# Ordering of the Pool constant and operand fills against the sync-queue writes of the softmax maxima rows in a macaron block (FFN, 16-head attention, FFN)

A Trainium2 kernel in raw Bass, reviewed for correctness before it was run.

## The reference

~~~python
import numpy as np
import jax
import jax.numpy as jnp
def _softmax(x, axis=-1):
    return jax.nn.softmax(x, axis=axis)
def _gelu(x):
    return jax.nn.gelu(x, approximate=True)
def _silu(x):
    return jax.nn.silu(x)
def _sigmoid(x):
    return jax.nn.sigmoid(x)
def _layernorm(x, axis=-1, eps=1e-05):
    m = jnp.mean(x, axis=axis, keepdims=True)
    v = jnp.var(x, axis=axis, keepdims=True)
    return (x - m) / jnp.sqrt(v + eps)
def _scatter_add(tgt, idx, src, axis=0):
    return tgt.at[idx].add(src)
def _segment_sum(src, seg, n):
    return jax.ops.segment_sum(src, seg, n)
kernel_name = 'mk_macaron_d1_jaxref_r8_3cca5e'
def setup_inputs(seed: int=0):
    np.random.seed(seed)
    _w = jnp.asarray
    def _L0_attn_setup():
        import jax, jax.numpy as jnp
        import numpy as np
        N_HEAD = 16
        D_K = 64
        D_V = 64
        EMBED = 128
        BATCH = 4
        SEQ = 256
        key = jax.random.key(seed)
        ks = jax.random.split(key, 12)
        s = lambda d: 1.0 / np.sqrt(d)
        u = lambda k, shape, d: jax.random.uniform(k, shape, jnp.float32, -s(d), s(d))
        return {'z': jax.random.normal(ks[0], (BATCH, SEQ, EMBED), jnp.float32), 'wq': u(ks[1], (EMBED, D_K), D_K), 'wk': u(ks[2], (EMBED, D_K), D_K), 'wv': u(ks[3], (EMBED, D_V), D_V), 'fcq_w': u(ks[4], (D_K, N_HEAD * D_K), D_K), 'fcq_b': u(ks[5], (N_HEAD * D_K,), N_HEAD * D_K), 'fck_w': u(ks[6], (D_K, N_HEAD * D_K), D_K), 'fck_b': u(ks[7], (N_HEAD * D_K,), N_HEAD * D_K), 'fcv_w': u(ks[8], (D_V, N_HEAD * D_V), D_V), 'fcv_b': u(ks[9], (N_HEAD * D_V,), N_HEAD * D_V), 'fco_w': u(ks[10], (N_HEAD * D_V, EMBED), EMBED), 'fco_b': u(ks[11], (EMBED,), EMBED)}
    _L0_attn_in = _L0_attn_setup()
    def _L0_ffn_setup():
        import jax, jax.numpy as jnp
        import numpy as np
        DIM = 128
        HIDDEN = 384
        SCALE = 1.0 / 127.0
        def _dequant(w_int, dtype):
            return w_int.astype(dtype) * jnp.asarray(SCALE, dtype)
        key = jax.random.key(seed)
        k_x, k_g, k_u, k_d = jax.random.split(key, 4)
        x = jax.random.normal(k_x, (4, 256, DIM), dtype=jnp.float32)
        w_gate = jax.random.randint(k_g, (HIDDEN, DIM), -127, 128, dtype=jnp.int32)
        w_up = jax.random.randint(k_u, (HIDDEN, DIM), -127, 128, dtype=jnp.int32)
        w_down = jax.random.randint(k_d, (DIM, HIDDEN), -127, 128, dtype=jnp.int32)
        return {'x': x, 'w_gate': w_gate, 'w_up': w_up, 'w_down': w_down}
    _L0_ffn_in = _L0_ffn_setup()
    _d = {'L0_attn_z': _L0_attn_in['z'], 'L0_attn_wq': _L0_attn_in['wq'], 'L0_attn_wk': _L0_attn_in['wk'], 'L0_attn_wv': _L0_attn_in['wv'], 'L0_attn_fcq_w': _L0_attn_in['fcq_w'], 'L0_attn_fcq_b': _L0_attn_in['fcq_b'], 'L0_attn_fck_w': _L0_attn_in['fck_w'], 'L0_attn_fck_b': _L0_attn_in['fck_b'], 'L0_attn_fcv_w': _L0_attn_in['fcv_w'], 'L0_attn_fcv_b': _L0_attn_in['fcv_b'], 'L0_attn_fco_w': _L0_attn_in['fco_w'], 'L0_attn_fco_b': _L0_attn_in['fco_b'], 'L0_ffn_w_gate': _L0_ffn_in['w_gate'], 'L0_ffn_w_up': _L0_ffn_in['w_up'], 'L0_ffn_w_down': _L0_ffn_in['w_down']}
    _x0 = _d['L0_attn_z']
    _d['L0_attn_z'] = jax.random.normal(jax.random.fold_in(jax.random.key(seed), 1), (1, 2048, 128), dtype=_x0.dtype)
    del _x0
    return _d
def reference(L0_attn_z, L0_attn_wq, L0_attn_wk, L0_attn_wv, L0_attn_fcq_w, L0_attn_fcq_b, L0_attn_fck_w, L0_attn_fck_b, L0_attn_fcv_w, L0_attn_fcv_b, L0_attn_fco_w, L0_attn_fco_b, L0_ffn_w_gate, L0_ffn_w_up, L0_ffn_w_down):
    def _L0_attn_ref(z, wq, wk, wv, fcq_w, fcq_b, fck_w, fck_b, fcv_w, fcv_b, fco_w, fco_b):
        import jax, jax.numpy as jnp
        import numpy as np
        N_HEAD = 16
        D_K = 64
        D_V = 64
        EMBED = 128
        BATCH = 4
        SEQ = 256
        b, n, _ = z.shape
        scale = jnp.sqrt(jnp.float32(D_K))
        q = z @ wq @ fcq_w + fcq_b
        k = z @ wk @ fck_w + fck_b
        v = z @ wv @ fcv_w + fcv_b
        q = q.reshape(b, n, N_HEAD, D_K)
        k = k.reshape(b, n, N_HEAD, D_K)
        v = v.reshape(b, n, N_HEAD, D_V)
        scores = jnp.einsum('bihd,bjhd->bhij', q, k) / scale
        attn = jax.nn.softmax(scores, axis=-1)
        out = jnp.einsum('bhij,bjhd->bihd', attn, v)
        out = out.reshape(b, n, N_HEAD * D_V)
        return out @ fco_w + fco_b
    def _L0_ffn_ref(x, w_gate, w_up, w_down):
        import jax, jax.numpy as jnp
        import numpy as np
        DIM = 128
        HIDDEN = 384
        SCALE = 1.0 / 127.0
        def _dequant(w_int, dtype):
            return w_int.astype(dtype) * jnp.asarray(SCALE, dtype)
        wg = _dequant(w_gate, x.dtype)
        wu = _dequant(w_up, x.dtype)
        wd = _dequant(w_down, x.dtype)
        gate = jnp.einsum('bsd,hd->bsh', x, wg)
        up = jnp.einsum('bsd,hd->bsh', x, wu)
        h = jax.nn.silu(gate) * up
        return jnp.einsum('bsh,dh->bsd', h, wd)
    x = L0_attn_z
    x = x + 0.5 * _L0_ffn_ref(_layernorm(x, axis=-1), L0_ffn_w_gate, L0_ffn_w_up, L0_ffn_w_down)
    x = x + _L0_attn_ref(_layernorm(x, axis=-1), L0_attn_wq, L0_attn_wk, L0_attn_wv, L0_attn_fcq_w, L0_attn_fcq_b, L0_attn_fck_w, L0_attn_fck_b, L0_attn_fcv_w, L0_attn_fcv_b, L0_attn_fco_w, L0_attn_fco_b)
    x = x + 0.5 * _L0_ffn_ref(_layernorm(x, axis=-1), L0_ffn_w_gate, L0_ffn_w_up, L0_ffn_w_down)
    return x
_drawn_inputs = setup_inputs
def setup_inputs(seed=0):
    import zlib
    import numpy as np
    out = dict(_drawn_inputs(seed))
    spreads = {}
    factors = {'L0_attn_wq': 8.0,
     'L0_attn_wk': 8.0,
     'L0_attn_wv': 8.0,
     'L0_attn_fcq_w': 8.0,
     'L0_attn_fcq_b': 8.0,
     'L0_attn_fck_w': 8.0,
     'L0_attn_fck_b': 200.0,
     'L0_attn_fcv_w': 8.0,
     'L0_attn_fcv_b': 64.0,
     'L0_attn_fco_w': 8.0,
     'L0_attn_fco_b': 200.0}
    for name, (base, spread) in spreads.items():
        noise = np.random.default_rng([zlib.crc32(name.encode()), seed]).standard_normal(out[name].shape)
        drawn = base * np.exp(spread * noise) if base else spread * noise
        out[name] = jnp.asarray(drawn.astype(out[name].dtype))
    for name, factor in factors.items():
        out[name] = (out[name] * factor).astype(out[name].dtype)
    return out
~~~

## The kernel before

This version failed with a data race:

~~~text
RaceCondition: Single-core race (core 0)
WRITE(QL0) without proper synchronization with prior op WRITE(QL0) which is Pool instruction #11, but this WRITE is only synchronized with Pool instructions through #7. The current op is SDMA packets on HWDGE queue of SP (qSPDynamicHW) engines 0,1 (#10 on engine 0).
Prior Instruction I-142 :  PL Memset wait:S[const_ready]>=5 out=[dt.float32@QL0_set+131072:[[2048, 64], [1, 2048]]] mode=Const constant=0  update:S[const_ready]++1
Current Instruction I-63 :  SP DMACopy wait:S[nm_rows_ready]>=1 out=[dt.float32@QL0_set+131072:[[2048, 2], [128, 4], [1, 128]]] in=[dt.float32@nm_rows_set:[[128, 8], [1, 1], [1, 128]]] queue=qSPDynamicHW mode=Copy oob_is_err=True cce_op=AluOpType.bypass single_packet=False ant_dge_precooked=False  update:S[nm_written]+=16
~~~

~~~python
from contextlib import ExitStack
import concourse.bass as bass
from concourse import mybir
F32 = mybir.dt.float32
F32R = mybir.dt.float32r
F16 = mybir.dt.float16
I32 = mybir.dt.int32
ALU = mybir.AluOpType
ACT = mybir.ActivationFunctionType
AXX = mybir.AxisListType.X
P = 128
SEQ, EMBED, HIDDEN = 2048, 128, 384
HEADS, DK = 16, 64
EPS = 1e-5
SCALE = 1.0 / 127.0
T_RANGE = 4096.0
TILES = SEQ // P
QB = 512
NQB = SEQ // QB
TPB = QB // P
KPS = 2
SPB = TILES // KPS
HC = HIDDEN // P
G_ALL = HEADS * NQB
STEPS = G_ALL * SPB
AHEAD = 2
LAG = 3
PAIR = 2 * NQB * SPB
FIRST = 6
ROUNDS = HEADS // 2 - 1
RING = 4
FFN_ORDER = [("T", 0), ("T", 1), ("H", 0), ("T", 2), ("H", 1), ("D", 0), ("T", 3), ("H", 2), ("D", 1),
             ("H", 3), ("D", 2), ("D", 3)]
def side_jobs(t):
    g, j = divmod(t, SPB)
    h, b = divmod(g, NQB)
    jobs = []
    if j == 1 and g + 1 < G_ALL:
        jobs.append(("maxima", g + 1, 0))
    if j % 2 == 0 and h + 1 < HEADS and b < 2:
        jobs.append(("k" if b == 0 else "q", h + 1, j // 2))
    if j == 3 and g >= 1:
        jobs.append(("sums", g - 1, 0))
    if j == 5 and g >= 1:
        jobs.append(("out", g - 1, 0))
    return jobs
def has_scores(t):
    return t < STEPS
def has_product(t):
    return LAG <= t < STEPS + LAG
def has_maxima(t):
    return t < STEPS - AHEAD * SPB
SIDE_PER_PAIR = sum(len(side_jobs(PAIR + t)) for t in range(PAIR))
CHAIN_PER_PAIR = 2 * (NQB + NQB) + 2 * (2 * NQB)
class Turn:
    def __init__(self, local, turn, absolute):
        self.local = local
        self.turn = turn
        self.absolute = absolute
    def value(self, n, per_pair):
        return n if self.turn is None else self.turn * per_pair + n
    def t(self, offset=0):
        return self.value(self.local + offset, PAIR)
def run_steps(engine, step):
    for n in range(FIRST):
        step(Turn(n, None, n))
    with engine.Fori(0, ROUNDS) as turn:
        for n in range(FIRST, FIRST + PAIR):
            step(Turn(n, turn, n + PAIR))
    for n in range(ROUNDS * PAIR + FIRST, STEPS + SPB):
        step(Turn(n, None, n))
class Count:
    def __init__(self, per_pair):
        self.n = 0
        self.per_pair = per_pair
        self.entered = None
    def add(self, at):
        if at.turn is not None and self.entered is None:
            self.entered = self.n
        if at.turn is None and self.entered is not None:
            assert self.n == self.entered + self.per_pair, (self.n, self.entered, self.per_pair)
            self.n = self.entered + ROUNDS * self.per_pair
            self.entered = None
        self.n += 1
    def value(self, at, n=None):
        return at.value(self.n if n is None else n, self.per_pair)
def build(nc, z, wq, wk, wv, fcq_w, fcq_b, fck_w, fck_b, fcv_w, fcv_b, fco_w, fco_b, w_gate, w_up, w_down,
          out):
    ctx = ExitStack()
    with ctx:
        def sb(name, shape, dt=F32):
            return ctx.enter_context(nc.sbuf_tensor(name, shape, dt))
        def sem(name):
            return ctx.enter_context(nc.semaphore(name))
        X = sb("X", [P, TILES, EMBED])
        XN = sb("XN", [P, TILES, EMBED])
        XT = sb("XT", [P, SEQ])
        OUT = XN
        stats = sb("stats", [P, TILES, 6])
        meanvar = sb("meanvar", [P, TILES, 2])
        std = sb("std", [P, TILES])
        rstd = sb("rstd", [P, TILES])
        ident = sb("ident", [P, P])
        ones = sb("ones", [P, P])
        ones16 = sb("ones16", [P, 32], F16)
        quarter = sb("quarter", [P, 2])
        epsc = sb("epsc", [P, 1])
        w_int = sb("w_int", [P, 3, HIDDEN], I32)
        w_deq = sb("w_deq", [P, 3, HIDDEN])
        w_t = sb("w_t", [P, 3, HIDDEN])
        work = sb("work", [P, 2 * HC * QB])
        hT = work[:, :].rearrange("p (r c q) -> p r c q", r=2, c=HC)
        Pf = work[:, 0:2 * KPS * QB].rearrange("p (r n) -> p r n", r=2)
        sg = sb("sg", [P, 2, QB])
        w_in = sb("w_in", [P, 3, 2, DK])
        fqk = sb("fqk", [P, 2 * HEADS * DK])
        fq, fk = (fqk[:, i * HEADS * DK:(i + 1) * HEADS * DK].rearrange("p (h d) -> p h d", h=HEADS)
                  for i in range(2))
        Pl = fqk[:, :].bitcast(F16).rearrange("p (r n) -> p r n", r=RING)
        fv = sb("fv", [DK, HEADS * DK])
        fvT = sb("fvT", [P, HEADS // 2, 2, DK])
        fo_u = sb("fo_u", [P, HEADS // 2 * EMBED])
        fo = fo_u[:, :].rearrange("p (c e) -> p c e", e=EMBED)
        U, sums = fo_u[:, 0:QB], fo_u[:, QB:2 * QB]
        b_rows = sb("b_rows", [HEADS, 4, DK])
        bv_rows = sb("bv_rows", [HEADS // 2, P])
        bo_row = sb("bo_row", [1, EMBED])
        bqk = sb("bqk", [P, HEADS, 2])
        bh = sb("bh", [P, 2])
        bv = sb("bv", [P, HEADS // 2])
        W4 = sb("W4", [P, HEADS, 4, DK], F32R)
        Wh = sb("Wh", [P, 4, 2, DK], F32R)
        TQ = sb("TQ", [P, SEQ], F32R)
        TK = sb("TK", [P, SEQ], F32R)
        TV = sb("TV", [P, SEQ])
        TT = sb("TT", [P, TILES, 2, DK], F16)
        amax = sb("amax", [P, 1])
        asafe = sb("asafe", [P, 1])
        arec = sb("arec", [P, 1])
        ascale = sb("ascale", [P, 1])
        aback = sb("aback", [P, 1])
        GG = sb("GG", [P, HEADS * EMBED])
        bout = sb("bout", [P, EMBED])
        KK = [sb(f"KK{i}", [P, SEQ], F32R) for i in range(2)]
        K1 = [sb(f"K1{i}", [P, SEQ], F32R) for i in range(2)]
        QQ = [sb(f"QQ{i}", [P, SEQ], F32R) for i in range(2)]
        QL = [sb(f"QL{i}", [P, SEQ], F32R) for i in range(2)]
        pm = sb("pm", [P, 2, TPB, TILES // TPB])
        nmax = sb("nmax", [P, TPB])
        nm_parts = sb("nm_parts", [P, 2, TPB])
        nm_rows = sb("nm_rows", [2 * TPB, P])
        Ph = sb("Ph", [P, RING, KPS * QB], F16)
        rsum = sb("rsum", [P, TPB])
        banks = ctx.enter_context(nc.psum_tensor("banks", [P, 8, QB], F32))
        S = [banks[:, 0:2, :], banks[:, 2:4, :]]
        MB, SIDE, UB, SUMB = (banks[:, i, :] for i in range(4, 8))
        gate_banks = [banks[:, 0, :], banks[:, 1, :]]
        up_banks = [banks[:, 2, :], banks[:, 3, :]]
        gen_banks = [banks[:, i, :] for i in range(4, 8)]
        x_in = [sem(f"x_in{i}") for i in range(NQB)]
        wffn_in, watt_in, wfc_in = sem("wffn_in"), sem("watt_in"), sem("wfc_in")
        const_ready = sem("const_ready")
        dve_chain = sem("dve_chain")
        deq_ready = sem("deq_ready")
        stats_ready, std_ready, xn_ready = sem("stats_ready"), sem("std_ready"), sem("xn_ready")
        gen_full, gen_free = sem("gen_full"), sem("gen_free")
        gate_full, silu_ready = sem("gate_full"), sem("silu_ready")
        up_full, h_ready = sem("up_full"), sem("h_ready")
        tv_ready, bout_ready, x_biased = sem("tv_ready"), sem("bout_ready"), sem("x_biased")
        first_max_full, first_max_free = sem("first_max_full"), sem("first_max_free")
        scores_ready, exp_done, lo_ready, product_done = (
            sem("scores_ready"), sem("exp_done"), sem("lo_ready"), sem("product_done"))
        max_full, max_free = sem("max_full"), sem("max_free")
        side_full, side_free = sem("side_full"), sem("side_free")
        u_free = sem("u_free")
        nm_ready, nm_rows_ready, nm_written = sem("nm_ready"), sem("nm_rows_ready"), sem("nm_written")
        dve_loop = sem("dve_loop")
        weights_ready = sem("weights_ready")
        out_ready, stored = sem("out_ready"), sem("stored")
        W_FILLS = 5
        FFN_FILLS = 2 * NQB
        block = ctx.enter_context(nc.Block())
        def write_maxima_rows(sp, g, count):
            sp.wait_ge(nm_rows_ready, count)
            ql = QL[g // NQB % 2]
            b = g % NQB
            sp.dma_start(ql[DK:DK + 2, QB * b:QB * (b + 1)].bitcast(F32), nm_rows[:, :]).then_inc(nm_written, 16)
        def n_of(at, g):
            return g if at.turn is None else g - 2 * NQB
        def head_of(at, h):
            return h if at.turn is None else at.turn * 2 + (h - 2)
        def stage_weights(head):
            own = bass.ds(head, 1)
            for twice in range(2):
                nc.vector.tensor_copy(Wh[:, :, twice, :],
                                      W4[:, own, :, :].bitcast(F32).rearrange("p o a d -> p (o a) d"))
            return nc.vector.tensor_copy(bh[:, :], bqk[:, own, :].rearrange("p o a -> p (o a)"))
        def evacuate_k(h, b, full, link_):
            own = slice(QB * b, QB * (b + 1))
            kk, k1 = KK[h % 2], K1[h % 2]
            nc.vector.tensor_scalar(k1[0:DK, own], full[0:DK, :], bh[0:DK, 1:2], None, ALU.add)
            link_(nc.vector.tensor_scalar(kk[:, own], full, bh[:, 1:2], None, ALU.add))
            return nc.vector.scalar_tensor_tensor(kk[DK:P, own], full[DK:P, :], bh[DK:P, 1:2],
                                                  kk[DK:P, own].bitcast(F32), ALU.add, ALU.subtract)
        def evacuate_q(h, b, full, link_):
            own = slice(QB * b, QB * (b + 1))
            qq, ql = QQ[h % 2], QL[h % 2]
            link_(nc.vector.tensor_scalar(qq[:, own], full, bh[:, 0:1], None, ALU.add))
            return nc.vector.scalar_tensor_tensor(ql[0:DK, own], full[0:DK, :], bh[0:DK, 0:1],
                                                  qq[0:DK, own].bitcast(F32), ALU.add, ALU.subtract)
        def negate_maxima(g, link_):
            link_(nc.vector.tensor_reduce(nmax[:, :], pm[:, g % 2, :, :], AXX, ALU.max, negate=True))
            link_(nc.vector.tensor_copy(nm_parts[:, 0, :].bitcast(F32R), nmax[:, :]))
            return nc.vector.tensor_tensor(nm_parts[:, 1, :].bitcast(F32R), nmax[:, :], nm_parts[:, 0, :],
                                           ALU.subtract)
        @block.sync
        def _(sp):
            z_view = z.rearrange("o (b t p) d -> b p (o t) d", p=P, t=TPB)
            for b in range(NQB):
                sp.dma_start(X[:, TPB * b:TPB * (b + 1), :], z_view[b]).then_inc(x_in[b], 16)
            for i, w in enumerate((wq, wk, wv)):
                for twice in range(2):
                    sp.dma_start(w_in[:, i, twice, :], w).then_inc(watt_in, 16)
            for g in range(1):
                write_maxima_rows(sp, g, g + 1)
            with sp.Fori(0, ROUNDS) as turn:
                for g in range(1, 1 + 2 * NQB):
                    write_maxima_rows(sp, g, turn * (2 * NQB) + (g + 1))
            for g in range(1 + ROUNDS * 2 * NQB, G_ALL):
                write_maxima_rows(sp, g, g + 1)
            out_view = out.rearrange("o (b t p) d -> b p (o t) d", p=P, t=TPB)
            for b in range(NQB):
                sp.wait_ge(out_ready, b + 1)
                sp.dma_start(out_view[b], OUT[:, TPB * b:TPB * (b + 1), :]).then_inc(stored, 16)
            sp.wait_ge(stored, 16 * NQB)
        @block.gpsimd
        def _(pool):
            def fill(ins, n):
                ins.then_inc(const_ready, 1)
                pool.wait_ge(const_ready, n)
            fill(nc.gpsimd.memset(ident[:, :], 0.0), 1)
            fill(nc.gpsimd.affine_select(out=ident[:, :], in_=ident[:, :], compare_op=ALU.not_equal, fill=1.0,
                                         base=0, pattern=[[-1, P]], channel_multiplier=1), 2)
            fill(nc.gpsimd.memset(ones[:, :], 1.0), 3)
            fill(nc.gpsimd.memset(ones16[:, :], 1.0), 4)
            fill(nc.gpsimd.memset(quarter[:, :], 1.0 / 32.0), 5)
            for i in range(2):
                fill(nc.gpsimd.memset(QL[i][DK:P, :].bitcast(F32), 0.0), 6 + 3 * i)
                fill(nc.gpsimd.memset(K1[i][DK:P, :].bitcast(F32), 0.0), 7 + 3 * i)
                fill(nc.gpsimd.memset(K1[i][DK:DK + 2, :].bitcast(F32), 1.0), 8 + 3 * i)
            pool.wait_ge(bout_ready, 1)
            pool.wait_ge(xn_ready, 2 * NQB)
            for t in range(TILES):
                nc.gpsimd.tensor_tensor(X[:, t, :], X[:, t, :], bout[:, :], ALU.add).then_inc(x_biased, 1)
            def step(at):
                t = at.absolute
                if not has_scores(t):
                    return
                pool.wait_ge(exp_done, at.t(1))
                if t >= RING:
                    pool.wait_ge(product_done, at.t(1 - RING))
                nc.gpsimd.tensor_tensor(Pl[:, t % RING, :], Pf[:, t % 2, :], Ph[:, t % RING, :],
                                        ALU.subtract).then_inc(lo_ready, 1)
            run_steps(nc.gpsimd, step)
        @block.scalar
        def _(act):
            for i, w in enumerate((w_gate, w_up)):
                act.dma_start(w_int[:, i, :].rearrange("p (c d) -> p c d", c=HC),
                              w.rearrange("(c p) d -> p c d", p=P)).then_inc(wffn_in, 16)
            act.dma_start(w_int[:, 2, :], w_down).then_inc(wffn_in, 16)
            for rows, w in ((b_rows[:, 0, :], fcq_b), (b_rows[:, 1, :], fcq_b),
                            (b_rows[:, 2, :], fck_b), (b_rows[:, 3, :], fck_b)):
                act.dma_start(rows, w.rearrange("(h d) -> h d", d=DK)).then_inc(wfc_in, 16)
            act.dma_start(bv_rows[:, :], fcv_b.rearrange("(h d) -> h d", d=P)).then_inc(wfc_in, 16)
            act.dma_start(bo_row[:, :], fco_b.rearrange("(o d) -> o d", o=1)).then_inc(wfc_in, 16)
            act.dma_start(fv[:, :], fcv_w).then_inc(wfc_in, 16)
            act.dma_start(fo[:, :, :], fco_w.rearrange("(c p) e -> p c e", p=P)).then_inc(wfc_in, 16)
            for f, w in ((fq, fcq_w), (fk, fck_w)):
                for half in range(2):
                    act.dma_start(f[DK * half:DK * (half + 1), :, :].rearrange("p h d -> p (h d)"),
                                  w).then_inc(wfc_in, 16)
            def layer_norm(n):
                act.wait_ge(stats_ready, n + 1)
                nc.scalar.activation(std[:, :], meanvar[:, :, 1], ACT.Sqrt, bias=epsc[:, :]).then_inc(std_ready, 1)
            def ffn(n):
                for b in range(NQB):
                    for c in range(HC):
                        k = (n * NQB + b) * HC + c
                        act.wait_ge(gate_full, k + 1)
                        if k >= 2:
                            act.wait_ge(h_ready, k - 1)
                        nc.scalar.activation(sg[:, k % 2, :], gate_banks[k % 2], ACT.Silu).then_inc(silu_ready, 1)
            layer_norm(0)
            ffn(0)
            layer_norm(1)
            def step(at):
                t = at.absolute
                if not has_scores(t):
                    return
                act.wait_ge(scores_ready, at.t(1))
                if t >= RING:
                    act.wait_ge(product_done, at.t(1 - RING))
                scores = S[t % 2]
                nc.scalar.activation(Ph[:, t % RING, :].rearrange("p (k q) -> p k q", k=KPS), scores, ACT.Exp)
                if t >= 2:
                    act.wait_ge(lo_ready, at.t(-1))
                nc.scalar.activation(Pf[:, t % 2, :].rearrange("p (k q) -> p k q", k=KPS), scores,
                                     ACT.Exp).then_inc(exp_done, 1)
            run_steps(nc.scalar, step)
            layer_norm(2)
            ffn(1)
        @block.vector
        def _(dve):
            chained = [0]
            gen = [0]
            def link(ins):
                chained[0] += 1
                ins.then_inc(dve_chain, 1)
                dve.wait_ge(dve_chain, chained[0])
            def take():
                gen[0] += 1
                dve.wait_ge(gen_full, gen[0])
                return gen_banks[(gen[0] - 1) % 4]
            def layer_norm(n):
                for t in range(TILES):
                    if n == 0 and t % TPB == 0:
                        dve.wait_ge(x_in[t // TPB], 16)
                    last = nc.vector.bn_stats(stats[:, t, :], X[:, t, :])
                link(last)
                for t in range(TILES):
                    last = nc.vector.bn_aggr(meanvar[:, t, :], stats[:, t, :])
                last.then_inc(stats_ready, 1)
                dve.wait_ge(stats_ready, n + 1)
                dve.wait_ge(std_ready, n + 1)
                link(nc.vector.reciprocal(rstd[:, :], std[:, :]))
                for t in range(TILES):
                    ins = nc.vector.tensor_scalar(XN[:, t, :], X[:, t, :], meanvar[:, t, 0:1], rstd[:, t:t + 1],
                                                  ALU.subtract, ALU.mult)
                    if t % TPB == TPB - 1:
                        ins.then_inc(xn_ready, 1)
            def ffn(n):
                for what, b in FFN_ORDER:
                    if what == "T":
                        nc.vector.tensor_copy(XT[:, QB * b:QB * (b + 1)], take()).then_inc(gen_free, 1)
                    elif what == "H":
                        for c in range(HC):
                            k = (n * NQB + b) * HC + c
                            dve.wait_ge(up_full, k + 1)
                            dve.wait_ge(silu_ready, k + 1)
                            nc.vector.tensor_tensor(hT[:, b % 2, c, :], up_banks[k % 2], sg[:, k % 2, :],
                                                    ALU.mult).then_inc(h_ready, 1)
                    else:
                        full = take().rearrange("p (t d) -> p t d", t=TPB)
                        own = slice(TPB * b, TPB * (b + 1))
                        ins = nc.vector.scalar_tensor_tensor((X if n == 0 else OUT)[:, own, :], full, 0.5,
                                                             X[:, own, :], ALU.mult, ALU.add)
                        ins.then_inc(gen_free, 1)
                        if n == 1:
                            dve.wait_ge(gen_free, gen[0])
                            nc.vector.tensor_copy(rsum[:, 0:1], epsc[:, :]).then_inc(out_ready, 1)
            nc.vector.memset(epsc[:, :], EPS).then_inc(dve_chain, 1)
            chained[0] += 1
            dve.wait_ge(wffn_in, 16 * 3)
            for i in range(3):
                nc.vector.tensor_scalar(w_deq[:, i, :], w_int[:, i, :], SCALE, None, ALU.mult).then_inc(deq_ready, 1)
            layer_norm(0)
            for i in range(3):
                nc.vector.tensor_copy(w_t[:, i, :], take()[:, 0:HIDDEN]).then_inc(gen_free, 1)
            full = take()
            nc.vector.tensor_scalar(bqk[:, :, 0], full[:, 0:HEADS], DK ** -0.5, None, ALU.mult)
            nc.vector.tensor_copy(bqk[:, :, 1], full[:, HEADS:2 * HEADS])
            nc.vector.tensor_copy(bv[:, :], full[:, 2 * HEADS:2 * HEADS + HEADS // 2]).then_inc(gen_free, 1)
            full = take().rearrange("p (c d) -> p c d", c=HEADS // 2)
            nc.vector.tensor_copy(fvT[:, :, 0, :], full)
            nc.vector.tensor_copy(fvT[:, :, 1, :], full).then_inc(gen_free, 1)
            ffn(0)
            dve.wait_ge(gen_free, gen[0])
            layer_norm(1)
            for i, (f, scale) in enumerate(((fq, DK ** -0.5), (fk, 1.0))):
                link(nc.vector.tensor_scalar(W4[:, :, 2 * i, :], f[:, :, :], scale, None, ALU.mult))
                link(nc.vector.scalar_tensor_tensor(W4[:, :, 2 * i + 1, :], f[:, :, :], scale,
                                                    W4[:, :, 2 * i, :].bitcast(F32), ALU.mult, ALU.subtract))
            for b in range(NQB):
                nc.vector.tensor_copy(XT[:, QB * b:QB * (b + 1)], take()).then_inc(gen_free, 1)
            link(stage_weights(0))
            for T in (TK, TQ):
                for b in range(NQB):
                    full, own = take(), slice(QB * b, QB * (b + 1))
                    link(nc.vector.tensor_copy(T[:, own], full))
                    nc.vector.tensor_tensor(T[DK:P, own], full[DK:P, :], T[DK:P, own].bitcast(F32),
                                            ALU.subtract).then_inc(gen_free, 1)
            for b in range(NQB):
                evacuate_k(0, b, take(), link).then_inc(gen_free, 1)
            for b in range(NQB):
                evacuate_q(0, b, take(), link).then_inc(gen_free, 1)
            for i in range(AHEAD * TPB * 2):
                tile, half = divmod(i, 2)
                g, tile = divmod(tile, TPB)
                dve.wait_ge(first_max_full, i + 1)
                nc.vector.reduce_max(pm[:, g, tile, 2 * half:2 * half + 2], S[i % 2], AXX).then_inc(first_max_free, 1)
            dve.wait_ge(first_max_free, AHEAD * TPB * 2)
            negate_maxima(0, link).then_inc(nm_ready, 1)
            nc.vector.tensor_copy(nm_rows[:, :], take()[0:2 * TPB, 0:P]).then_inc(nm_rows_ready, 1)
            dve.wait_ge(nm_rows_ready, 1)
            nc.vector.tensor_copy(rsum[:, 0:1], epsc[:, :]).then_inc(gen_free, 1)
            for b in range(NQB):
                ins = nc.vector.tensor_copy(TV[:, QB * b:QB * (b + 1)], take())
                ins.then_inc(gen_free, 1)
            dve.wait_ge(gen_free, gen[0])
            link(nc.vector.tensor_reduce(amax[:, :], TV[:, :], AXX, ALU.max, apply_absolute_value=True))
            link(nc.vector.tensor_scalar(asafe[:, :], amax[:, :], 1e-30, None, ALU.max))
            link(nc.vector.reciprocal(arec[:, :], asafe[:, :]))
            link(nc.vector.tensor_scalar(ascale[:, :], arec[:, :], T_RANGE, None, ALU.mult))
            link(nc.vector.tensor_scalar(aback[:, :], asafe[:, :], 1.0 / T_RANGE, None, ALU.mult))
            nc.vector.tensor_scalar(TV[:, :], TV[:, :], ascale[:, :], None, ALU.mult).then_inc(tv_ready, 1)
            half_tiles = TILES // 2
            for i in range(2):
                full = take().rearrange("p (t d) -> p t d", t=half_tiles)
                own = slice(half_tiles * i, half_tiles * (i + 1))
                link(nc.vector.tensor_copy(TT[:, own, 0, :], full))
                nc.vector.tensor_tensor(TT[:, own, 1, :], full, TT[:, own, 0, :], ALU.subtract).then_inc(gen_free, 1)
            for i in range(4):
                nc.vector.tensor_scalar(GG[:, QB * i:QB * (i + 1)], take(), aback[:, :], None,
                                        ALU.mult).then_inc(gen_free, 1)
            nc.vector.tensor_copy(bout[:, :], take()[:, 0:EMBED]).then_inc(gen_free, 1)
            dve.wait_ge(gen_free, gen[0])
            nc.vector.tensor_copy(rsum[:, 0:1], epsc[:, :]).then_inc(bout_ready, 1)
            side = Count(SIDE_PER_PAIR)
            chain = Count(CHAIN_PER_PAIR)
            def step(at):
                t = at.absolute
                g, j = divmod(t, SPB)
                b = g % NQB
                def loop_link(ins):
                    chain.add(at)
                    ins.then_inc(dve_loop, 1)
                    dve.wait_ge(dve_loop, chain.value(at))
                if j == LAG and g >= 1 and g - 1 < G_ALL:
                    dve.wait_ge(product_done, at.t(-LAG))
                    nc.vector.tensor_copy(U[:, :], UB)
                    nc.vector.tensor_copy(sums[:, :], SUMB).then_inc(u_free, 1)
                if has_maxima(t):
                    for i in range(2):
                        dve.wait_ge(max_full, at.value(2 * at.local + i + 1, 2 * PAIR))
                        chunk = 2 * (j % 2) + i
                        nc.vector.reduce_max(pm[:, g % 2, j // 2, chunk:chunk + 1], MB, AXX).then_inc(max_free, 1)
                if j == 0 and g + 1 < G_ALL:
                    if g >= 1:
                        dve.wait_ge(max_free, at.value(2 * at.local, 2 * PAIR))
                    negate_maxima(g + 1, loop_link).then_inc(nm_ready, 1)
                for job, n, i in side_jobs(t):
                    side.add(at)
                    dve.wait_ge(side_full, side.value(at))
                    if job == "maxima":
                        dve.wait_ge(nm_written, at.value(16 * n_of(at, n), 16 * 2 * NQB))
                        nc.vector.tensor_copy(nm_rows[:, :], SIDE[0:2 * TPB, 0:P]).then_inc(nm_rows_ready, 1)
                        dve.wait_ge(nm_rows_ready, at.value(n_of(at, n) + 1, 2 * NQB))
                        nc.vector.tensor_copy(amax[:, :], epsc[:, :]).then_inc(side_free, 1)
                    elif job == "k":
                        evacuate_k(n, i, SIDE, loop_link).then_inc(side_free, 1)
                    elif job == "q":
                        evacuate_q(n, i, SIDE, loop_link).then_inc(side_free, 1)
                    elif job == "sums":
                        nc.vector.reciprocal(rsum[:, :], SIDE[:, 0:2 * TPB].rearrange("p (t o) -> p t o", o=2)[:, :, 0]
                                             ).then_inc(side_free, 1)
                    else:
                        dve.wait_ge(side_free, side.value(at, side.n - 1))
                        if g == 1:
                            dve.wait_ge(x_biased, TILES)
                        for q in range(TPB):
                            tile = TPB * (n % NQB) + q
                            ins = nc.vector.scalar_tensor_tensor(X[:, tile, :], SIDE[:, P * q:P * (q + 1)],
                                                                 rsum[:, q:q + 1], X[:, tile, :], ALU.mult, ALU.add)
                        ins.then_inc(side_free, 1)
                if b == 2 and j == SPB - 1 and g // NQB + 2 < HEADS:
                    stage_weights(head_of(at, g // NQB + 2)).then_inc(weights_ready, 1)
            stage_weights(1).then_inc(weights_ready, 1)
            run_steps(nc.vector, step)
            dve.wait_ge(side_free, side.n)
            layer_norm(2)
            ffn(1)
        @block.tensor
        def _(pe):
            gen = [0]
            def give():
                gen[0] += 1
                if gen[0] > 4:
                    pe.wait_ge(gen_free, gen[0] - 4)
                return gen_banks[(gen[0] - 1) % 4]
            def transpose(to, of):
                k, m = of.shape
                return nc.tensor.transpose(to, of, ident[0:k, 0:k])
            def block_transposes(n, b):
                full = give()
                pe.wait_ge(xn_ready, n * NQB + b + 1)
                for i in range(TPB):
                    last = transpose(full[:, P * i:P * (i + 1)], XN[:, TPB * b + i, :])
                last.then_inc(gen_full, 1)
            def ffn(n, emptied):
                blocks_emptied = {}
                done = emptied
                for what, b in FFN_ORDER:
                    if what == "T":
                        block_transposes(2 * n if n else 0, b)
                        done += 1
                        blocks_emptied[b] = done
                    elif what == "H":
                        pe.wait_ge(gen_free, blocks_emptied[b])
                        for c in range(HC):
                            k = (n * NQB + b) * HC + c
                            if k >= 2:
                                pe.wait_ge(h_ready, k - 1)
                            for full, w, done_sem in ((gate_banks, 0, gate_full), (up_banks, 1, up_full)):
                                nc.tensor.matmul(full[k % 2], w_t[:, w, P * c:P * (c + 1)],
                                                 XT[:, QB * b:QB * (b + 1)], start=True, stop=True
                                                 ).then_inc(done_sem, 1)
                    else:
                        full = give()
                        done += 1
                        pe.wait_ge(h_ready, (n * NQB + b + 1) * HC)
                        for i in range(TPB):
                            for c in range(HC):
                                last = nc.tensor.matmul(full[:, P * i:P * (i + 1)],
                                                        hT[:, b % 2, c, P * i:P * (i + 1)],
                                                        w_t[:, 2, P * c:P * (c + 1)], start=c == 0, stop=c == HC - 1)
                        last.then_inc(gen_full, 1)
            def project(full, parts, T, b):
                for i in range(2):
                    last = nc.tensor.matmul(full, Wh[:, parts + i, :, :].rearrange("p a d -> p (a d)"),
                                            T[:, QB * b:QB * (b + 1)], start=i == 0, stop=i == 1)
                return last
            pe.wait_ge(const_ready, 2)
            for i in range(3):
                full = give()
                pe.wait_ge(deq_ready, i + 1)
                for c in range(HC):
                    last = transpose(full[:, P * c:P * (c + 1)], w_deq[:, i, P * c:P * (c + 1)])
                last.then_inc(gen_full, 1)
            full = give()
            pe.wait_ge(wfc_in, 16 * 12)
            transpose(full[:, 0:HEADS], b_rows[:, 0:2, :].rearrange("p a d -> p (a d)"))
            transpose(full[:, HEADS:2 * HEADS], b_rows[:, 2:4, :].rearrange("p a d -> p (a d)"))
            transpose(full[:, 2 * HEADS:2 * HEADS + HEADS // 2], bv_rows[:, :]).then_inc(gen_full, 1)
            full = give()
            for c in range(HEADS // 2):
                last = transpose(full[:, DK * c:DK * (c + 1)], fv[:, P * c:P * (c + 1)])
            last.then_inc(gen_full, 1)
            pe.wait_ge(gen_free, 3)
            ffn(0, W_FILLS)
            for b in range(NQB):
                block_transposes(1, b)
            base = gen[0]
            pe.wait_ge(watt_in, 16 * 6)
            def input_projection(i):
                for b in range(NQB):
                    full = give()
                    pe.wait_ge(gen_free, base - NQB + b + 1)
                    nc.tensor.matmul(full, w_in[:, i, :, :].rearrange("p a d -> p (a d)"),
                                     XT[:, QB * b:QB * (b + 1)], start=True, stop=True).then_inc(gen_full, 1)
            input_projection(1)
            input_projection(0)
            for parts, T, before in ((2, TK, base + NQB), (0, TQ, base + 2 * NQB)):
                for b in range(NQB):
                    full = give()
                    pe.wait_ge(gen_free, before - NQB + NQB - (NQB - 1 - b))
                    project(full, parts, T, b).then_inc(gen_full, 1)
            pe.wait_ge(gen_free, gen[0])
            for i in range(AHEAD * TPB * 2):
                tile, half = divmod(i, 2)
                if i >= 2:
                    pe.wait_ge(first_max_free, i - 1)
                for c in range(2):
                    keys = QB * (2 * half + c)
                    last = nc.tensor.matmul(S[i % 2][:, c, :], QQ[0][:, P * tile:P * (tile + 1)],
                                            KK[0][:, keys:keys + QB], start=True, stop=True)
                last.then_inc(first_max_full, 1)
            full = give()
            pe.wait_ge(nm_ready, 1)
            transpose(full[0:2 * TPB, 0:P], nm_parts[:, :, :].rearrange("p a t -> p (a t)")).then_inc(gen_full, 1)
            input_projection(2)
            pe.wait_ge(tv_ready, 1)
            for i in range(2):
                full = give()
                for t in range(TILES // 2):
                    tile = TILES // 2 * i + t
                    last = transpose(full[:, DK * t:DK * (t + 1)], TV[0:DK, P * tile:P * (tile + 1)])
                last.then_inc(gen_full, 1)
            for i in range(4):
                full = give()
                for k in range(4):
                    h = 4 * i + k
                    rows = slice(DK * (h % 2), DK * (h % 2 + 1))
                    last = nc.tensor.matmul(full[:, P * k:P * (k + 1)],
                                            fvT[rows, h // 2, :, :].rearrange("p a d -> p (a d)"),
                                            fo[rows, h // 2, :], start=True, stop=True)
                last.then_inc(gen_full, 1)
            full = give()
            for c in range(HEADS // 2):
                nc.tensor.matmul(full[:, 0:EMBED], bv[:, c:c + 1].to_broadcast([P, P]), fo[:, c, :],
                                 start=c == 0, stop=False)
            nc.tensor.matmul(full[:, 0:EMBED], ones[0:1, :], bo_row[:, :], start=False, stop=True
                             ).then_inc(gen_full, 1)
            pe.wait_ge(gen_free, gen[0])
            pe.wait_ge(first_max_free, AHEAD * TPB * 2)
            pe.wait_ge(const_ready, 11)
            side = Count(SIDE_PER_PAIR)
            def maxima(at, i):
                t = at.absolute
                g, j = divmod(t, SPB)
                gm = g + AHEAD
                hm, bm = divmod(gm, NQB)
                tile = TPB * bm + j // 2
                keys = QB * (2 * (j % 2) + i)
                if t > 0 or i > 0:
                    pe.wait_ge(max_free, at.value(2 * at.local + i, 2 * PAIR))
                nc.tensor.matmul(MB, QQ[hm % 2][:, P * tile:P * (tile + 1)], KK[hm % 2][:, keys:keys + QB],
                                 start=True, stop=True).then_inc(max_full, 1)
            def step(at):
                t = at.absolute
                g, j = divmod(t, SPB)
                b, h = g % NQB, g // NQB
                if has_scores(t):
                    if j == 0:
                        pe.wait_ge(nm_written, at.value(16 * (n_of(at, g) + 1), 16 * 2 * NQB))
                    if t >= 2:
                        pe.wait_ge(exp_done, at.t(-1))
                    cols = slice(QB * b, QB * (b + 1))
                    for k in range(KPS):
                        tile = KPS * j + k
                        keys = slice(P * tile, P * (tile + 1))
                        nc.tensor.matmul(S[t % 2][:, k, :], KK[h % 2][:, keys], QQ[h % 2][:, cols],
                                         start=True, stop=False)
                        last = nc.tensor.matmul(S[t % 2][:, k, :], K1[h % 2][:, keys], QL[h % 2][:, cols],
                                                start=False, stop=True)
                    last.then_inc(scores_ready, 1)
                if has_maxima(t):
                    if b == 2 and j == 0:
                        pe.wait_ge(side_free, side.value(at))
                    maxima(at, 0)
                if has_product(t):
                    s = t - LAG
                    js = s % SPB
                    pe.wait_ge(lo_ready, at.t(1 - LAG))
                    if js == 0 and s >= SPB:
                        pe.wait_ge(u_free, at.value(n_of(at, s // SPB), 2 * NQB))
                    for k in range(KPS):
                        tile = KPS * js + k
                        nc.tensor.matmul(UB, TT[:, tile, :, :].rearrange("p a d -> p (a d)"),
                                         Ph[:, s % RING, QB * k:QB * (k + 1)], start=js == 0 and k == 0, stop=False,
                                         skip_group_check=True)
                    for k in range(KPS):
                        tile = KPS * js + k
                        nc.tensor.matmul(UB[DK * k:DK * (k + 1), :], TT[:, tile, 0, :],
                                         Pl[:, s % RING, QB * k:QB * (k + 1)], start=False, stop=js == SPB - 1,
                                         skip_group_check=True)
                    for i in range(4):
                        part = (Ph, Pl)[i // 2]
                        last = nc.tensor.matmul(SUMB[32 * i:32 * (i + 1), :], ones16[:, :],
                                                part[:, s % RING, QB * (i % 2):QB * (i % 2 + 1)],
                                                start=js == 0, stop=js == SPB - 1)
                    last.then_inc(product_done, 1)
                if has_maxima(t):
                    maxima(at, 1)
                for job, n, i in side_jobs(t):
                    if side.n:
                        pe.wait_ge(side_free, side.value(at))
                    side.add(at)
                    if job == "maxima":
                        pe.wait_ge(nm_ready, at.value(n_of(at, n) + 1, 2 * NQB))
                        last = transpose(SIDE[0:2 * TPB, 0:P], nm_parts[:, :, :].rearrange("p a t -> p (a t)"))
                    elif job in "kq":
                        if job == "k" and i == 0:
                            pe.wait_ge(weights_ready, at.value(n - (0 if at.turn is None else 2), 2))
                        last = project(SIDE, 2 if job == "k" else 0, TK if job == "k" else TQ, i)
                    elif job == "sums":
                        pe.wait_ge(u_free, at.value(n_of(at, n) + 1, 2 * NQB))
                        for q in range(TPB):
                            last = nc.tensor.matmul(SIDE[:, 2 * q:2 * q + 2], sums[:, P * q:P * (q + 1)],
                                                    quarter[:, :], start=True, stop=True)
                    else:
                        head = head_of(at, n // NQB)
                        for q in range(TPB):
                            last = nc.tensor.matmul(SIDE[:, P * q:P * (q + 1)], U[:, P * q:P * (q + 1)],
                                                    GG[:, bass.ds(head * EMBED, EMBED)], start=True, stop=True)
                    last.then_inc(side_full, 1)
            run_steps(nc.tensor, step)
            pe.wait_ge(side_free, side.n)
            ffn(1, gen[0])
_INPUTS = ("z", "wq", "wk", "wv", "fcq_w", "fcq_b", "fck_w", "fck_b", "fcv_w", "fcv_b", "fco_w", "fco_b")
_FFN = ("w_gate", "w_up", "w_down")
def kernel(**inputs):
    import numpy as np
    import concourse.bacc as bacc
    from concourse.bass_utils import run_bass_kernel_spmd
    nc = bacc.Bacc("TRN2", target_bir_lowering=False, num_devices=1)
    arrays, args = {}, {}
    for name in _INPUTS + _FFN:
        a = np.ascontiguousarray(inputs[("L0_attn_" if name in _INPUTS else "L0_ffn_") + name])
        arrays[f"in_{name}"] = a
        args[name] = nc.dram_tensor(f"in_{name}", a.shape, mybir.dt.from_np(a.dtype), kind="ExternalInput").ap()
    args["out"] = nc.dram_tensor("out", (1, SEQ, EMBED), F32, kind="ExternalOutput").ap()
    build(nc, **args)
    result = run_bass_kernel_spmd(nc, [arrays], core_ids=[0])
    return result.results[0]["out"]
~~~

## The change

The kernel runs a half-step FFN, attention over 2048 tokens and a second half-step FFN on hand-placed semaphores. Negated row maxima enter the score matmul as two extra rows of `QL` against rows of ones in `K1`; Pool zeroes the lower half of `QL`, then the SP queue writes the two rows by DMA. The change makes SP wait until all eleven Pool fills have finished before its first row write. That puts the memset of `QL` ahead of every DMA into the same rows.

~~~diff
--- before.py
+++ after.py
@@ -220,8 +220,9 @@
                 sp.dma_start(X[:, TPB * b:TPB * (b + 1), :], z_view[b]).then_inc(x_in[b], 16)
             for i, w in enumerate((wq, wk, wv)):
                 for twice in range(2):
                     sp.dma_start(w_in[:, i, twice, :], w).then_inc(watt_in, 16)
+            sp.wait_ge(const_ready, 11)
             for g in range(1):
                 write_maxima_rows(sp, g, g + 1)
             with sp.Fori(0, ROUNDS) as turn:
                 for g in range(1, 1 + 2 * NQB):
~~~

## The check

The check is the build for the chip, then a run in the instruction-level simulator with its race detector on. The run must end, and the outputs must be finite and agree with the reference within bounds. The ways it can end:

A. it passes
B. a data race: two accesses to the same memory (SBUF, PSUM or DRAM) that nothing orders, a PSUM bank conflict among them
C. a semaphore race: a wait that different increments can meet, or an increment or clear that is not ordered with a wait and can change what the wait sees
D. deadlock or hang: instructions wait on each other for ever, whether the build finds the cycle, the simulator stops, or the run times out
E. NaN or inf turns up in an output or on the way
F. wrong values: finite, but they differ from the reference by more than the check allows
G. a read of memory that was never written or still holds another tile's data, or an access out of bounds
H. the build refuses the kernel: no space, an operand or instruction that the hardware rules do not allow, or a check of the builder such as low-precision accumulation
I. the chip stops the program with an error

## The review, before the run

**The changed place.** `fill` increments `const_ready` once per instruction: five constants, then three per `i` for two `i`, so 11. Pool waits only on itself there, so `sp.wait_ge(const_ready, 11)` cannot hang. It orders both `QL` memsets before all 64 row DMAs, and the reported race is closed.

**Row DMAs afterwards.** DVE rewrites `nm_rows` for group n only after `nm_written >= 16*n`, so one such DMA is in flight at a time. PE reads group g's rows after `16*(g+1)`. Reuse of `QL[h%2]` eight groups later is ordered through `side_full` and `nm_rows_ready`. Safe.

**Loop rings.**
- `Ph` and `Pl` slot t%4: `product_done >= t-3` covers s = t-4. Safe.
- `Pf` slot t%2: `lo_ready >= t-1`. Safe.
- `S[t%2]`: `exp_done >= t-1`. Safe.
- `MB`: `max_full`/`max_free` alternate. Safe.
- `UB`, `SUMB`: `u_free >= g` before the next start. Safe.

**Counts.** 40 side jobs and 32 chain links per pair match the code. At t=454, the first step after the loop, PE calls `side.value(at)` before `add` corrects the count, so it waits for 44 instead of 284. `maxima(at, 1)` has just waited `max_free >= 909`. DVE gives that increment after step 453's `out` job, so `SIDE` is still safe.

**`x_biased`.** `if g == 1` never holds: the prologue has g=0, and the loop's absolute g starts at 8. The wait is never emitted. Pool's X additions precede its step instructions, and PE waits `lo_ready` before the first `out`, so order still holds.

**Aliases.** `Pf`/`hT`, `Pl`/`fq,fk`, `U,sums`/`fo` and `OUT`/`XN` each have a path through PE or `bout_ready`. Safe.

**Numerics.** The hi/lo splits of q, k, weights, P and V are consistent. The 1/32 in `quarter` matches 32 equal rows per quadrant. No fault found.

**Other readers of Pool's fills.** This is the place that deserves the least trust.
- `ident` (fills 1 and 2): PE starts with `pe.wait_ge(const_ready, 2)`. Safe.
- `ones16`, `quarter`, `K1`, `QL`: read after `pe.wait_ge(const_ready, 11)`. Safe.
- `ones` is fill 3, `fill(nc.gpsimd.memset(ones[:, :], 1.0), 3)`. Its only reader is the output-bias matmul, `nc.tensor.matmul(full[:, 0:EMBED], ones[0:1, :], bo_row[:, :], start=False, stop=True)`. That line stands before `pe.wait_ge(const_ready, 11)`, so PE has waited only for 2.

An indirect order has to be ruled out. Up to that matmul PE waits on `gen_free`, `tv_ready`, `nm_ready`, `first_max_free`, `h_ready`, `xn_ready`, `deq_ready` and input DMAs. DVE and ACT have by then waited on each other, PE and input DMAs, never on Pool. SP's new knowledge reaches PE only through `nm_written`, first waited in the step code, after the matmul.

The earlier message supports this. The `QL0` memset is fill 6 and Pool instruction #11, so fill 2 is #7 and `ones` is #8. The SP DMA, ordered behind PE and DVE, was "only synchronized with Pool instructions through #7". Nothing raises that figure for PE before the bias matmul.

Elapsed time does not help. The `QL0` memset had no long dependency and the DMA came after the whole first FFN, yet it was reported. The detector goes by semaphore order.

The old run stopped earlier: the g=0 row DMA issues when `nm_rows` is ready, while the bias matmul comes after the V projection, the `TT` transposes and `GG`. The new wait lets the run reach it. Expected report: PE READ of `ones` against the Pool memset. Moving the PE wait for `const_ready` above that matmul, or raising the first wait to 3, would close it.

Chances: A 6%, B 88%, C 1%, D 1%, E 0.5%, F 2%, G 0.5%, H 0.5%, I 0.5%.

Forecast: B

## The result

The version failed with a data race.

~~~text
PsumBankConflict: PSUM bank conflict (core 0): PE WRITE(banks) and the earlier PE WRITE(banks) both use PSUM bank 4, partitions 0-31, and nothing orders them: the earlier instruction is PE instruction #202 and engine PE is only synchronized with PE instructions through #185. PSUM collision: two Tensor Engine matmuls from different row tiles (stationary operands at SBUF partitions 0 and 64, tiling mode 64x128) write the same PSUM bank quadrant (partitions 0-127 and 0-127) without ordering. The PE array runs different row tiles of one tiling mode concurrently; on trn2 this is NRT error 1004 (PSUM_COLLISION) at 4 or more fp32 columns per matmul and silently wrong sums at 1-2 columns. Order the two with a semaphore wait, or put them on different banks. (neuron-cc's scheduler fences such pairs, in a pass concourse does not run; Tile serializes the accesses to each PSUM bank.)
Prior Instruction I-3733 :  PE Matmult wait:S[gen_free]>=37 out=[dt.float32@banks_set+2048:[[4096, 128], [1, 128]]] in=[dt.float32@fo_u_set:[[1024, 64], [1, 128]], dt.float32@fvT_set:[[1024, 64], [1, 128]]] start_tensor_calc=True stop_tensor_calc=True tile_size=(64, 128) tile_position=(0, 0) 
Current Instruction I-3734 :  PE Matmult out=[dt.float32@banks_set+2176:[[4096, 128], [1, 128]]] in=[dt.float32@fo_u_set+65536:[[1024, 64], [1, 128]], dt.float32@fvT_set+65536:[[1024, 64], [1, 128]]] start_tensor_calc=True stop_tensor_calc=True tile_size=(64, 128) tile_position=(64, 0) 
~~~

## The repair

A later version passed the same check. Against the failing version:

~~~diff
--- before.py
+++ after.py
@@ -421,7 +421,8 @@
                 link(nc.vector.tensor_copy(TT[:, own, 0, :], full))
                 nc.vector.tensor_tensor(TT[:, own, 1, :], full, TT[:, own, 0, :], ALU.subtract).then_inc(gen_free, 1)
             for i in range(4):
-                nc.vector.tensor_scalar(GG[:, QB * i:QB * (i + 1)], take(), aback[:, :], None,
+                own = GG[:, :].rearrange("p (a k r e) -> p a k r e", a=2, k=4, r=2)[:, i // 2, :, i % 2, :]
+                nc.vector.tensor_scalar(own, take().rearrange("p (k e) -> p k e", k=4), aback[:, :], None,
                                         ALU.mult).then_inc(gen_free, 1)
             nc.vector.tensor_copy(bout[:, :], take()[:, 0:EMBED]).then_inc(gen_free, 1)
             dve.wait_ge(gen_free, gen[0])
@@ -589,13 +590,14 @@
             for i in range(4):
                 full = give()
                 for k in range(4):
-                    h = 4 * i + k
+                    h = 8 * (i // 2) + 2 * k + i % 2
                     rows = slice(DK * (h % 2), DK * (h % 2 + 1))
                     last = nc.tensor.matmul(full[:, P * k:P * (k + 1)],
                                             fvT[rows, h // 2, :, :].rearrange("p a d -> p (a d)"),
                                             fo[rows, h // 2, :], start=True, stop=True)
                 last.then_inc(gen_full, 1)
             full = give()
+            pe.wait_ge(const_ready, 11)
             for c in range(HEADS // 2):
                 nc.tensor.matmul(full[:, 0:EMBED], bv[:, c:c + 1].to_broadcast([P, P]), fo[:, c, :],
                                  start=c == 0, stop=False)
@@ -603,7 +605,6 @@
                              ).then_inc(gen_full, 1)
             pe.wait_ge(gen_free, gen[0])
             pe.wait_ge(first_max_free, AHEAD * TPB * 2)
-            pe.wait_ge(const_ready, 11)
             side = Count(SIDE_PER_PAIR)
             def maxima(at, i):
                 t = at.absolute
~~~

## Which parts matter

Each of these was run through the same check:

- the repair without its part at lines 606 to 606 (from `pe.wait_ge(const_ready, 11)`) of the failing version: passed the check
- only the part of the repair at lines 592 to 592 (from `h = 4 * i + k`) of the failing version: failed with a data race ("RaceCondition: Single-core race (core 0) / READ(ones) without proper synchronization with prior op WRITE(ones) which is Pool instruction #8, but this READ is only synchronized with Pool instructions through #7. / Prior Instruction I-137 :  PL Memset wait:S[const_ready]>=2 out=[dt.float32@ones_set:[[128, 128], [1, 128]]] mode=Const constant=1065353216  update:S[const_ready]++1")
- the repair without its part at lines 424 to 424 (from `nc.vector.tensor_scalar(GG[:, QB * i:QB * (i + 1)], take(), aback[:, :`) of the failing version: gave wrong values ("output 0 (1, 2048, 128): relative error 1.145e+00 (under 2e-2 is asked for); farthest at (0, 883, 56): -1588.6707763671875 for 828.898193359375")
- the repair without its part at lines 599 to 599 (from `for c in range(HEADS // 2):`) of the failing version: failed with a data race ("RaceCondition: Single-core race (core 0) / READ(ones) without proper synchronization with prior op WRITE(ones) which is Pool instruction #8, but this READ is only synchronized with Pool instructions through #7. / Prior Instruction I-137 :  PL Memset wait:S[const_ready]>=2 out=[dt.float32@ones_set:[[128, 128], [1, 128]]] mode=Const constant=1065353216  update:S[const_ready]++1")
- only the part of the repair at lines 424 to 424 (from `nc.vector.tensor_scalar(GG[:, QB * i:QB * (i + 1)], take(), aback[:, :`) of the failing version: failed with a data race, as before
- only the part of the repair at lines 599 to 599 (from `for c in range(HEADS // 2):`) of the failing version: failed with a data race, as before

## Why

**The lines.** The fault lies in the `GG` loop, which the change did not touch:

- `h = 4 * i + k`
- `rows = slice(DK * (h % 2), DK * (h % 2 + 1))`
- `last = nc.tensor.matmul(full[:, P * k:P * (k + 1)],`

The four matmuls of one trip write one bank, `full`. Their heads are consecutive, so `h % 2` alternates. The operands start at partitions 0, 64, 0, 64, which are two row tiles of the 64x128 tiling mode. Only the last of the four carries an increment, and no wait stands between them.

**Which trip.** PE takes banks through `give()`. Before `GG` it has taken 5 weight fills, 8 in `ffn(0)`, 4 for the transposes of the second layer norm, 8 for two input projections, 8 for `KK` and `QQ`, 1 for the maxima, 4 for V and 2 for `TT`: 40 in all. Trip i=0 is the 41st. It waits for `gen_free` at 41 - 4 = 37 and gets `gen_banks[0]`, bank 4. The message shows `wait:S[gen_free]>=37` and offset 2048 = 4 * 512. The second matmul, k=1, is at 2176 = 2048 + 128 with `tile_position=(64, 0)`.

PE is "only synchronized with PE instructions through #185". With the 16 `TT` transposes as #186 to #201, that is everything up to `tv_ready`. Nothing covers #202.

**Why now.** The earlier version stopped at the first row DMA, which depends on the 34th fill. The new `sp.wait_ge(const_ready, 11)` closed that race, and the run reached the 41st.

**The repair.**

- `h = 8 * (i // 2) + 2 * k + i % 2` gives all four heads of a trip the parity `i % 2`. Each bank then has one row tile, and the other row tile goes to another bank. This cures the conflict; it does not silence the check. Run alone, it removes the bank conflict, and the next report is the race on `ones`.
- The `GG` copy with `own` is required by the new head order. Twelve of the sixteen bank slots (i, k) now hold another head, and the view `(a k r e)` puts slot (i, k) at head 8a + 2k + r, with a = i // 2 and r = i % 2. Without this part the run gave wrong values, relative error 1.145. Alone, it left the data race.
- `pe.wait_ge(const_ready, 11)` ahead of the bias matmuls cures a second, independent race: PE had waited for only two Pool fills, and `ones` is the third. Without it the run fails on `READ(ones)`. Alone, it does not change the result.
- Deleting the old `pe.wait_ge(const_ready, 11)` is tidying. The repair without that deletion passed.

So three parts are needed: one for the bank conflict (by reading: the repair without the `h` line was not run), one to keep the head layout right, one for `ones`.

**Not settled.** The runs do not say whether the late read of `ones` would ever return stale data. A semaphore wait between the two row tiles, which the tool also offers, was not run.

## On a chip

Yes for the bank conflict: the Trainium skill's PSUM page says that two TensorE writes from different row tiles of one tiling mode into one bank and quadrant raise error 1004 at four or more fp32 columns per matmul, measured on trn2, and these matmuls write 128 columns each. For the read of `ones`, nothing shown measures harm; on a chip the memset has most likely ended long before, but only elapsed time orders it.

## The review in hindsight

The letter was right, but the cause that was forecast is not the one that came first. The `ones` race it named is real: with only the `h` line repaired, the tool reports `READ(ones)` against "Pool instruction #8" with PE known "through #7", the very numbers the review derived.

The step that went wrong is "The new wait lets the run reach it." The clause before it, "the bias matmul comes after the V projection, the `TT` transposes and `GG`", is right, but it lists `GG` as ground to be crossed, and the step assumed that ground clean. Its PSUM checks covered the loop's banks (`S`, `MB`, `UB`, `SUMB`, `SIDE`) and hand-overs between engines, but never two PE writes to one bank from different row tiles.

Reading the loop for k=0 and k=1 would have shown it: `rows` is 0:64, then 64:128, both outputs lie in the same `full`, and no wait stands between. One of the two remedies proposed, a `const_ready` wait ahead of the bias matmul, is right for `ones`; added alone, with the old wait left in place, it still failed as before, since the bank conflict comes first.

## What to carry to other kernels

When the operands of successive matmuls start at different partitions, list for each PSUM bank and quadrant the row tiles that write it; two different row tiles of one tiling mode in one bank and quadrant need between them a semaphore wait that covers the first one's completion or an explicit drain, or separate banks, even though both writers are the same engine. When matmuls are regrouped over banks, carry the new order through the copy that empties them, or the values come out permuted. After a repair lets a simulation run further, check all the unchanged code between the old stop and the next suspected place, since the first fault on that stretch is the one reported.
